# Projection plus identity, with language-biased expert gating and low-rank expert terms

A Trainium2 kernel in raw Bass, and a series of changes to it. Each change is traced through the code, then its result is given.

The kernel first builds a combined weight in the four blocks of `c_plain` from seven block products (`Q_P2` to `Q_P4`), each taken in `HALF` steps with operands split into a high and a low float32r part. It then walks the tokens in pairs of 128-row tiles: the Tensor engine multiplies the split tokens and block sums by the split weights into PSUM, and the Vector and Scalar engines form gate logits, pick the top two experts and move the sums into `rows`. GpSimd prepares the constants and takes part in `lang_bias`, which is added to the gate logits. Engines are ordered only by hand-written semaphores, and dependent small Vector steps go through `link`, which raises `vec` and waits for a count starting at `base`. The Sync queue loads each pair and stores it once counters such as `tails_out`, `a_out` and `d_out` reach that pair; the Scalar queue stores a part of the last one.

## The inputs

The reference program's inputs, by name, type and shape:

~~~text
x: float32 [32, 64, 1024]
itok_B_0_7: int32 [32]
L0_cond_W: float32 [1024, 1024]
L0_cond_Wr: float32 [8, 1024]
L0_cond_A: float32 [8, 16, 1024]
L0_cond_B: float32 [8, 1024, 16]
L0_ffn_W: float32 [1024, 1024]
L0_ffn_b: float32 [1024]
L0_ffn_A: float32 [4, 8, 1024]
L0_ffn_Bm: float32 [4, 1024, 8]
L0_ffn_Wr: float32 [4, 1024]
~~~

## The kernel

This version passes the check below. Parts that the changes do not touch are left out, as marked.

~~~python
import concourse.bass as bass
from concourse import mybir
from contextlib import ExitStack
def adaln_ffn_kernel(nc, part_2, part_1, part_3, part_4, tokens, gate_proj, mix_rows, language, out):
    F32 = mybir.dt.float32
    F32R = mybir.dt.float32r
    I32 = mybir.dt.int32
    U32 = mybir.dt.uint32
    ALU = mybir.AluOpType
    ACT = mybir.ActivationFunctionType
    AX = mybir.AxisListType
    P = 128
    BANK = 512
    D = out.shape[1]
    KC = D // P
    HALF = KC // 2
    TILES = out.shape[0] // P
    PAIRS = TILES // 2
    E1 = 8
    ER1 = gate_proj.shape[2] - E1
    R1 = ER1 // E1
    E2 = 4
    MIX = mix_rows.shape[0]
# ... lines 24 to 26 left out
    LANG_BIAS = 5.0
    HB = part_4.shape[2]
    HZ = D // 2
    HSEC = HB - HZ
    ROWS_A = HALF * P
    MCOLS = 2 * HB
    WIDE = 354
    HTAIL = HB - WIDE
    ZT = HZ - WIDE
    GH = (ER1 + E1) // 2
    NARROW = GH + HTAIL
    GATE_AT = WIDE - GH
    SEC_AT = GH + ZT
    STORED = 3 * P
    CUT = (0, 2 * P, HB)
    WARM_UP = 7
    STEPS_F = 7 * HALF
    RING = 6
    Q_P2, Q_P1, Q_P5, Q_P3, Q_P6, Q_P7, Q_P4 = range(7)
    C22, C11, C12, C21 = range(4)
    B11, B22, B21 = range(3)
    T1, T2, T3, T4 = range(4)
    S2, S1, S3, S4 = range(4)
    S_MADE = {S2: 2, S1: 2, S3: 3, S4: 4}
    S_NO_FIRST = {S2: 1, S1: 2, S3: 3, S4: 4}
    S_NO = {S2: 1, S3: 2, S1: 3, S4: 4}
    BANK_A, BANK_B, BANK_C, BANK_D, BANK_T, BANK_U, BANK_WARM = 3, 0, 1, 2, 4, 7, 7
    BANK_NA, BANK_NB, BANK_NC = 6, 7, 4
    FIRST_BANK = (0, 0, 1, 1)
    SECOND_BANK = (2, 3, 6, 7)
    RT_BANK = 4
    ctx = ExitStack()
    with ctx:
        def sb(name, shape, dt=F32):
            return ctx.enter_context(nc.sbuf_tensor(name, shape, dt))
        def sem(name):
            return ctx.enter_context(nc.semaphore(name))
# ... lines 64 to 68 left out
        with nc.sbuf_tensor("c_plain", [P, 4, HALF, HB], F32) as c_plain:
# ... lines 70 to 95 left out
        with nc.sbuf_tensor("bt_high", [P, KC, P], F32R) as bt_high, \
                nc.sbuf_tensor("bt_low", [P, KC, P], F32R) as bt_low:
            pass
        stage = sb("stage", [P, 2, D])
        IN_W = ROWS_A + P + HB
        with nc.sbuf_tensor("in_1", [P, HALF, IN_W], F32) as in_1, \
                nc.sbuf_tensor("in_2", [P, HALF, IN_W], F32) as in_2, \
                nc.sbuf_tensor("in_3", [P, HALF, 2 * ROWS_A + HB], F32) as in_3, \
                nc.sbuf_tensor("in_4", [P, HALF, HB], F32) as in_4, \
                nc.sbuf_tensor("a_sum", [P, HALF, ROWS_A], F32) as a_sum, \
                nc.sbuf_tensor("a_high", [P, RING, ROWS_A], F32R) as a_high, \
                nc.sbuf_tensor("a_low", [P, RING, ROWS_A], F32R) as a_low, \
                nc.sbuf_tensor("b_high", [P, RING, HB], F32R) as b_high, \
                nc.sbuf_tensor("b_low", [P, RING, HB], F32R) as b_low:
# ... lines 110 to 114 left out
        def block_pair(n, name, highs, lows):
            highs[n] = sb(name + "_high", [P, HALF, WIDE], F32R)
            lows[n] = sb(name + "_low", [P, HALF, WIDE], F32R)
# ... lines 118 to 135 left out
        sums = ctx.enter_context(nc.psum_tensor("sums", [P, 8, BANK], F32))
# ... lines 137 to 149 left out
        A_OF = {Q_P2: a12, Q_P1: a11, Q_P5: s1, Q_P3: s4, Q_P6: s2, Q_P7: s3, Q_P4: a22}
        B_OF = {Q_P2: b21, Q_P1: b11, Q_P5: t1, Q_P3: b22, Q_P6: t2, Q_P7: t3, Q_P4: t4}
        LOW_RANK = {Q_P2: HALF, Q_P1: 0, Q_P5: 0, Q_P3: HALF}
        low_rank_in = {Q_P2: in_2[:, :, ROWS_A + HB:IN_W], Q_P1: in_1[:, :, ROWS_A + HB:IN_W]}
        gate_in = c_plain[:, C12, :, :].rearrange("p k c -> p (k c)")[:, 0:KC * (ER1 + E1)]
        mix_in = c_plain[0:MIX, C12, :, :].rearrange("p k c -> p (k c)")[:, KC * (ER1 + E1):KC * (ER1 + E1) + D]
        c0_sum = c_plain[:, C22, 0, :]
        tn_high = {T1: t_narrow[:, C22, :, 0:NARROW], T2: ct_high[:, 0:HALF, 1, :],
                   T3: t_narrow[:, C11, :, 0:NARROW], T4: t_narrow[:, C12, :, NARROW:2 * NARROW]}
        tn_low = {T1: t_narrow[:, C21, :, 0:NARROW], T2: ct_low[:, 0:HALF, 1, :],
                  T3: t_narrow[:, C12, :, 0:NARROW], T4: t_narrow[:, C22, :, NARROW:2 * NARROW]}
        cn_high = {B11: ct_high[:, 0:HALF, 0, :], B21: ct_high[:, HALF:KC, 0, :], B22: ct_high[:, HALF:KC, 1, :]}
        cn_low = {B11: ct_low[:, 0:HALF, 0, :], B21: ct_low[:, HALF:KC, 0, :], B22: ct_low[:, HALF:KC, 1, :]}
        TN_ORDER = (T1, T3, T2, T4)
        here_1 = [sem(f"here_1_{k}") for k in range(HALF)]
        here_2 = [sem(f"here_2_{k}") for k in range(HALF)]
        here_3 = [sem(f"here_3_{k}") for k in range(HALF)]
        here_4 = [sem(f"here_4_{k}") for k in range(HALF)]
        here_2_first = [sem(f"here_2_first_{i}") for i in range(3)]
        gate_here = sem("gate_here")
        mix_here = sem("mix_here")
        lang_here = sem("lang_here")
        lang_made = sem("lang_made")
        lang_matched = sem("lang_matched")
        ident_made = sem("ident_made")
        mask_made = sem("mask_made")
        expert_made = sem("expert_made")
        first_high = sem("first_high")
        first_b_high = sem("first_b_high")
        first_low = sem("first_low")
        second_a_high = sem("second_a_high")
        second_b_high = sem("second_b_high")
        second_b_low = sem("second_b_low")
        op_a_high = sem("op_a_high")
        op_b_high = sem("op_b_high")
        op_split = sem("op_split")
        f_s1 = sem("f_s1")
        f_s2 = sem("f_s2")
        f_s3 = sem("f_s3")
        f_s4 = sem("f_s4")
        f_t1 = sem("f_t1")
        f_t2 = sem("f_t2")
# ... lines 192 to 279 left out
        c_done = sem("c_done")
        d_done = sem("d_done")
        tails_out = sem("tails_out")
        a_out = sem("a_out")
        b_out = sem("b_out")
        c_out = sem("c_out")
        d_out = sem("d_out")
        stored = [sem("stored_0"), sem("stored_1")]
        stored_a = sem("stored_a")
        ones_made = sem("ones_made")
        s_first = stage[:, :, :].rearrange("p t (h k c) -> p (t h) k c", h=2, c=P)
        def as_f32(t):
            return t.bitcast(F32)
        def bank(n, a=0, b=WIDE):
            return sums[:, n, a:b]
        def narrow_bank(n):
            return sums[:, n, 0:NARROW]
        def tails(a, b):
            return sums[:, BANK_T:BANK_T + 2, 0:2 * NARROW].rearrange("p t (h c) -> p t h c", h=2)[:, :, :, a:b]
        def tail_of_tile(t, a, b):
            return sums[:, BANK_T + t, 0:2 * NARROW].rearrange("p (h c) -> p h c", h=2)[:, :, a:b]
        def z_of(t, a, b):
            return t.rearrange("p (h c) -> p h c", h=2)[:, :, a:b]
        rows_tail = rows[:, :, :].rearrange("p t (h c) -> p t h c", h=2)[:, :, :, WIDE:HZ]
        def wide_at(h):
            return slice(h * HZ, h * HZ + WIDE)
        def row_tile(dt):
            at = (dt + 2) % HALF * P
            return slice(at, at + P)
        def of_step(n):
            return n // HALF, n % HALF
        def row_sums(dt, p, a=0, b=None):
            b = CUT[p + 1] - CUT[p] if b is None else b
            if p == 0:
                return sums[:, FIRST_BANK[dt], dt % 2 * CUT[1] + a:dt % 2 * CUT[1] + b]
            return sums[:, SECOND_BANK[dt], a:b]
        def rt_sums(p, a=0, b=None):
            b = CUT[p + 1] - CUT[p] if b is None else b
            return sums[:, RT_BANK + p, a:b]
        def two_tiles(lower, p):
            if p == 0:
                return sums[:, FIRST_BANK[2 * lower], :].rearrange("p (t c) -> p t c", t=2)
            n = SECOND_BANK[2 * lower]
            return sums[:, n:n + 2, 0:HB - CUT[1]]
        def two_rows(c, lower, p):
            return c_plain[:, c, 2 * lower:2 * lower + 2, CUT[p]:CUT[p + 1]]
        def wide_of(c):
            return c_plain[:, c, :, 0:WIDE]
        def tail_of(c):
            return c_plain[:, c, :, WIDE:HB]
        def tail_part(t, c):
            h = HALF if c in (C21, C22) else 0
            return t[:, h:h + HALF, 1 if c in (C12, C22) else 0, GH:NARROW]
        def narrow_of(c):
            return c_plain[:, c, :, GATE_AT:HB]
        def ut_plain_at(partitions, c, n):
            h, c = divmod(c, P // 2)
            return narrow[partitions, :, h, c:c + n]
        def ut_plain_half(h):
            return narrow[:, :, h, 0:P // 2]
        def half_of(t, h):
            return t[:, :, h * P // 2:(h + 1) * P // 2]
        def stored_at(h):
            return slice(h * HZ, h * HZ + STORED)
        def sync_program(sp):
# ... lines 345 to 350 left out
            for k in range(HALF):
                sp.dma_start(in_3[:, k, :], part_3[k]).then_inc(here_3[k], 16)
            for k in range(HALF):
                sp.dma_start(in_4[:, k, :], part_4[k]).then_inc(here_4[k], 16)
            sp.dma_start(gate_in, gate_proj.rearrange("p k c -> p (k c)")).then_inc(gate_here, 16)
            sp.dma_start(mix_in, mix_rows).then_inc(mix_here, 16)
            sp.dma_start(lang_i[:, :], language).then_inc(lang_here, 16)
            for odd in range(2):
                sp.dma_start(rows[:, odd, :], tokens[odd]).then_inc(x_here[odd], 16)
            def load_pair(j):
                sp.wait_ge(s_made, 4 * j)
                for odd in range(2):
                    sp.wait_ge(x_split[odd], j)
                    sp.dma_start(stage[:, odd, :], tokens[2 * j + odd]).then_inc(x_here[odd], 16)
            def store(j):
                sp.wait_ge(tails_out, j + 1)
                sp.wait_ge(a_out, j + 1)
                sp.wait_ge(c_out, j + 1)
                sp.dma_start(out[bass.ds(2 * j * P, P), :], rows[:, 0, :]).then_inc(stored[0], 16)
                sp.wait_ge(b_out, j + 1)
                sp.wait_ge(d_out, j + 1)
                sp.dma_start(out[bass.ds((2 * j + 1) * P, P), :], rows[:, 1, :]).then_inc(stored[1], 16)
            def store_last(j):
                def block_out(t, h):
                    at = stored_at(h)
                    return sp.dma_start(out[(2 * j + t) * P:(2 * j + t + 1) * P, at], rows[:, t, at])
                def tail_out(t):
                    return sp.dma_start(z_of(out[(2 * j + t) * P:(2 * j + t + 1) * P, :], STORED, HZ),
                                        z_of(rows[:, t, :], STORED, HZ))
                sp.wait_ge(tails_out, j + 1)
                tail_out(0).then_inc(stored[0], 16)
                tail_out(1).then_inc(stored[1], 16)
# ... lines 383 to 402 left out
        def gpsimd_program(pool):
            nc.gpsimd.memset(ident[:, :], 0.0).then_inc(ident_made, 1)
            pool.wait_ge(ident_made, 1)
            nc.gpsimd.affine_select(out=ident[:, :], in_=ident[:, :], compare_op=ALU.not_equal, fill=1.0,
                                    base=0, pattern=[[-1, P]], channel_multiplier=1).then_inc(ident_made, 1)
            nc.gpsimd.iota(expert_no[:, :], pattern=[[1, E1]], base=0, channel_multiplier=0,
                           allow_small_or_imprecise_dtypes=True).then_inc(expert_made, 1)
            nc.gpsimd.memset(mix_is_low[:, :], 0.0).then_inc(mask_made, 1)
            pool.wait_ge(mask_made, 1)
            nc.gpsimd.memset(mix_is_low[2 * ER2:3 * ER2, :], 1.0).then_inc(mask_made, 1)
            pool.wait_ge(mask_made, 2)
            nc.gpsimd.affine_select(out=mix_is_low[:, :], in_=mix_is_low[:, :], compare_op=ALU.not_equal, fill=1.0,
                                    base=-(MIX - 1), pattern=[[0, 1]], channel_multiplier=1).then_inc(mask_made, 1)
            pool.wait_ge(mask_made, 3)
            nc.gpsimd.tensor_scalar(mix_sign[:, :], mix_is_low[:, :], -2.0, 1.0, ALU.mult, ALU.add)\
                .then_inc(mask_made, 1)
            pool.wait_ge(lang_here, 16)
            nc.gpsimd.tensor_copy(lang_f[:, :], lang_i[:, :]).then_inc(lang_made, 1)
            pool.wait_ge(lang_matched, 1)
            nc.gpsimd.tensor_scalar(lang_bias[:, :, :], lang_bias[:, :, :], LANG_BIAS, None, ALU.mult)\
                .then_inc(lang_made, 1)
        def scalar_program(act):
            act.dma_start(in_2[:, 0, ROWS_A:ROWS_A + CUT[1]], part_2[0, :, ROWS_A:ROWS_A + CUT[1]])\
                .then_inc(here_2_first[1], 16)
            act.dma_start(in_2[:, 0, ROWS_A + CUT[1]:IN_W], part_2[0, :, ROWS_A + CUT[1]:IN_W])\
                .then_inc(here_2_first[2], 16)
            def copy(out_, in_):
                return nc.scalar.activation(out_, in_, ACT.Copy)
            act.wait_ge(here_2_first[0], 16)
            copy(a_high[:, 0, 2 * P:ROWS_A], a12[:, 0, 2 * P:ROWS_A]).then_inc(first_high, 1)
            act.wait_ge(here_2[0], 16)
            copy(a_high[:, 0, 0:2 * P], a12[:, 0, 0:2 * P]).then_inc(first_high, 1)
            act.wait_ge(here_2_first[2], 16)
            copy(b_high[:, 0, CUT[1]:HB], b21[:, 0, CUT[1]:HB]).then_inc(first_high, 1)
            copy(bt_high[:, HALF, :], low_rank_in[Q_P2][:, 0, :]).then_inc(first_high, 1)
            def round_step(n):
# ... lines 439 to 445 left out
                elif q == Q_P5:
                    act.wait_ge(f_s1, k + 1)
                    act.wait_ge(f_t1, k + 1)
                elif q == Q_P3:
                    act.wait_ge(f_s4, k + 1)
                    act.wait_ge(here_4[k], 16)
                elif q == Q_P6:
                    act.wait_ge(f_s2, k + 1)
                    act.wait_ge(f_t2, k + 1)
                elif q == Q_P7:
                    act.wait_ge(f_s3, k + 1)
                    act.wait_ge(f_t3, k + 1)
                else:
                    act.wait_ge(f_t4, k + 1)
                ins = copy(a_high[:, n % RING, :], A_OF[q][:, k, :])
                if n == 1:
# ... lines 462 to 467 left out
            def copy_out(q, c):
                for lower in range(2):
                    act.wait_ge(lower_done if lower else upper_done, q + 1)
                    for p in range(2):
                        copy(two_rows(c, lower, p), two_tiles(lower, p)).then_inc(copied_out, 1)
            def round_x(j, odd, x=stage):
                act.wait_ge(x_here[odd], 16 * j + 16)
                copy(st_high[:, odd, :, :].rearrange("p k c -> p (k c)"), x[:, odd, :]).then_inc(x_rounded[odd], 1)
            def round_s(j, n, plain=s_plain):
                act.wait_ge(s_made, 4 * j + S_MADE[n])
                copy(s_high[:, n, :, :], plain[:, n, :, :]).then_inc(s_rounded, 1)
            def round_tail(c):
                copy(tail_part(ct_high, c), tail_of(c)).then_inc(ct_rounded, 1)
            def round_block(n, c):
                copy(cw_high[n][:, :, :], wide_of(c)).then_inc(cw_rounded, 1)
            def round_t(n, c):
                copy(t_high[n][:, :, :], wide_of(c)).then_inc(t_rounded, 1)
# ... lines 485 to 498 left out
            act.wait_ge(gate_here, 16)
            copy(ct_high[:, :, :, 0:GH], gate_in.rearrange("p (k h c) -> p k h c", k=KC, h=2)).then_inc(gate_high, 1)
            round_step(14)
            act.wait_ge(mix_here, 16)
# ... lines 503 to 548 left out
            def round_tn(n, made):
                act.wait_ge(made, 1)
                copy(tn_high[n], narrow_of(C12 if n == T3 else C11)).then_inc(tn_rounded, 1)
            def round_next(j, n, done):
                act.wait_ge(done, j)
                round_s(j, n)
            def pair(j, first=False, second=False, last=False):
# ... lines 556 to 563 left out
                if steady:
                    act.wait_ge(tails_out, j)
                    act.wait_ge(p1n_done, j - 1)
                    copy(narrow[:, 1, 0, :], narrow_bank(BANK_NA)).then_inc(r1n_read, 1)
# ... lines 568 to 605 left out
                act.wait_ge(v_turned, j + 1)
                copy(vt[2 * ER2:3 * ER2, :, :], vt_plain[0:ER2, :, :])
                copy(vt[0:ER2, :, :], vt_plain[0:ER2, :, :]).then_inc(v_rounded, 1)
                if not first and not last:
                    round_next(j + 1, S3, p7_done)
                if not steady:
                    if not first:
                        act.wait_ge(stored[0], 16 * j)
                    act.wait_ge(tails_done, j + 1)
                    copy(rows_tail, tails(GH, SEC_AT)).then_inc(tails_out, 1)
                if not last:
                    act.wait_ge(p4_done, j + 1)
                    round_x(j + 1, 1)
                if not first:
                    act.wait_ge(stored[0], 16 * j)
                act.wait_ge(a_done, j + 1)
                copy(rows[:, 0, wide_at(0)], bank(BANK_A)).then_inc(a_out, 1)
                if first:
                    round_next(j + 1, S2, p6_done)
# ... lines 625 to 632 left out
            act.wait_ge(a_out, PAIRS)
            act.wait_ge(tails_out, PAIRS)
            act.dma_start(out[(TILES - 2) * P:(TILES - 1) * P, stored_at(0)], rows[:, 0, stored_at(0)])\
                .then_inc(stored_a, 16)
        def vector_program(dve):
            dve.wait_ge(ident_made, 2)
            nc.vector.tensor_scalar(vt[3 * ER2:MIX, :, :], ident[3 * ER2:MIX, :].unsqueeze(1).to_broadcast([2, 2, P]),
                                    0.0, 1.0, ALU.mult, ALU.add).then_inc(ones_made, 1)
            def low_part(dst, src, high):
                return nc.vector.tensor_tensor(dst, src, as_f32(high), ALU.subtract)
            def minus(dst, a, b):
                return nc.vector.tensor_tensor(dst, a, b, ALU.subtract)
            dve.wait_ge(here_2_first[1], 16)
            nc.vector.tensor_copy(b_high[:, 0, 0:CUT[1]], b21[:, 0, 0:CUT[1]]).then_inc(first_b_high, 1)
            dve.wait_ge(first_high, 1)
            low_part(a_low[:, 0, 2 * P:ROWS_A], a12[:, 0, 2 * P:ROWS_A], a_high[:, 0, 2 * P:ROWS_A])\
                .then_inc(first_low, 1)
            dve.wait_ge(first_b_high, 1)
            low_part(b_low[:, 0, 0:CUT[1]], b21[:, 0, 0:CUT[1]], b_high[:, 0, 0:CUT[1]]).then_inc(first_low, 1)
            dve.wait_ge(first_high, 2)
            low_part(a_low[:, 0, 0:2 * P], a12[:, 0, 0:2 * P], a_high[:, 0, 0:2 * P]).then_inc(first_low, 1)
            dve.wait_ge(first_high, 3)
            low_part(b_low[:, 0, CUT[1]:HB], b21[:, 0, CUT[1]:HB], b_high[:, 0, CUT[1]:HB]).then_inc(first_low, 1)
            dve.wait_ge(first_high, 4)
            low_part(bt_low[:, HALF, :], low_rank_in[Q_P2][:, 0, :], bt_high[:, HALF, :]).then_inc(op_split, 1)
            def split_step(n):
                q, k = of_step(n)
                dve.wait_ge(op_a_high, n)
                low_part(a_low[:, n % RING, :], A_OF[q][:, k, :], a_high[:, n % RING, :])
                if q in (Q_P2, Q_P1):
                    c = LOW_RANK[q] + k
                    low_part(bt_low[:, c, :], low_rank_in[q][:, k, :], bt_high[:, c, :])
                dve.wait_ge(op_b_high, n - 1)
                low_part(b_low[:, n % RING, :], B_OF[q][:, k, :], b_high[:, n % RING, :]).then_inc(op_split, 1)
            def add_identity(c):
                at = c * HALF * HB
                diagonal = c_plain[:, :, :, :].rearrange("p b k c -> p (b k c)")[:, at:at + HALF * (HB + P)]
                diagonal = diagonal.rearrange("p (k c) -> p k c", c=HB + P)[:, :, 0:P]
                return nc.vector.tensor_tensor(diagonal, diagonal, ident[:, :].unsqueeze(1).to_broadcast([P, HALF, P]),
                                               ALU.add)
            def make_s1_t1(k):
                dve.wait_ge(here_3[k], 16)
                nc.vector.tensor_tensor(s1[:, k, :], a21[:, k, :], a22[:, k, :], ALU.add).then_inc(f_s1, 1)
                minus(t1[:, k, :], b12[:, k, :], b11[:, k, :]).then_inc(f_t1, 1)
            def make_s2(k):
                dve.wait_ge(f_s1, k + 1)
                minus(s2[:, k, :], s1[:, k, :], a11[:, k, :]).then_inc(f_s2, 1)
            def make_s4(k, n=1):
                dve.wait_ge(f_s2, k + n)
                minus(s4[:, k:k + n, :], a12[:, k:k + n, :], s2[:, k:k + n, :]).then_inc(f_s4, n)
            def make_t2(k, n=1):
                for i in range(k, k + n):
                    dve.wait_ge(here_4[i], 16)
                dve.wait_ge(f_t1, k + n)
                minus(t2[:, k:k + n, :], b22[:, k:k + n, :], t1[:, k:k + n, :]).then_inc(f_t2, n)
            def make_s3():
                dve.wait_ge(f_s1, HALF)
                minus(s3, a11, a21).then_inc(f_s3, HALF)
            def make_t3():
                dve.wait_ge(f_t1, HALF)
                minus(t3, b22, b12).then_inc(f_t3, HALF)
            def make_t4():
                dve.wait_ge(f_t2, HALF)
                minus(t4, b21, t2).then_inc(f_t4, HALF)
            def add_out(q, c, lower, onto):
                if lower:
                    dve.wait_ge(stepped, (q + 1) * HALF)
                else:
                    dve.wait_ge(upper_done, q + 1)
                for p in range(2):
                    nc.vector.tensor_tensor(two_rows(c, lower, p), two_tiles(lower, p), two_rows(onto, lower, p),
                                            ALU.add).then_inc(added_out, 1)
            def split_x(j, odd, x=stage):
                dve.wait_ge(x_rounded[odd], j + 1)
                low_part(st_low[:, odd, :, :].rearrange("p k c -> p (k c)"), x[:, odd, :],
                         st_high[:, odd, :, :].rearrange("p k c -> p (k c)")).then_inc(x_split[odd], 1)
            def split_s(j, n, plain=s_plain, no=S_NO):
                dve.wait_ge(s_rounded, 4 * j + no[n])
                low_part(s_low[:, n, :, :], plain[:, n, :, :], s_high[:, n, :, :]).then_inc(s_split, 1)
            TAIL_ORDER = (C11, C12, C22, C21)
            def add_s(j, n, plain, x=stage):
                def block_of(odd, h):
                    return x[:, odd, h * HALF * P:(h + 1) * HALF * P]
                def s_of(n):
                    return plain[:, n, :, :].rearrange("p k c -> p (k c)")
                if n == S1:
# ... lines 719 to 721 left out
                    dve.wait_ge(x_here[1], 16 * j + 16)
                    nc.vector.tensor_tensor(s_of(S1), block_of(1, 0), block_of(1, 1), ALU.add).then_inc(s1_made, 1)
                elif n == S2:
                    dve.wait_ge(s1_made, j + 1)
                    minus(s_of(S2), s_of(S1), block_of(0, 0)).then_inc(s_made, 2)
                elif n == S3:
                    minus(s_of(S3), block_of(0, 0), block_of(1, 0)).then_inc(s_made, 1)
                else:
                    dve.wait_ge(s_made, 4 * j + 2)
                    minus(s_of(S4), block_of(0, 1), s_of(S2)).then_inc(s_made, 1)
            MADE = (S1, S2, S3, S4)
            def split_tail(c):
                dve.wait_ge(ct_rounded, TAIL_ORDER.index(c) + 1)
                low_part(tail_part(ct_low, c), tail_of(c), tail_part(ct_high, c)).then_inc(ct_split, 1)
            def split_block(n, c):
                dve.wait_ge(cw_rounded, n + 1)
                low_part(cw_low[n][:, :, :], wide_of(c), cw_high[n][:, :, :]).then_inc(cw_split, 1)
            def split_t(n, c):
                dve.wait_ge(t_rounded, n + 1)
                low_part(t_low[n][:, :, :], wide_of(c), t_high[n][:, :, :]).then_inc(t_split, 1)
            def make_t(dst, a, b, made):
                minus(wide_of(dst), wide_of(a), wide_of(b)).then_inc(made, 1)
            dve.wait_ge(here_2[1], 16)
            nc.vector.tensor_copy(b_high[:, 1, :], b21[:, 1, :]).then_inc(second_b_high, 1)
            dve.wait_ge(second_b_high, 1)
            low_part(b_low[:, 1, :], b21[:, 1, :], b_high[:, 1, :]).then_inc(second_b_low, 1)
            dve.wait_ge(op_a_high, 1)
            low_part(a_low[:, 1, :], a12[:, 1, :], a_high[:, 1, :])
            low_part(bt_low[:, HALF + 1, :], low_rank_in[Q_P2][:, 1, :], bt_high[:, HALF + 1, :]).then_inc(op_split, 1)
            for n in range(2, 8):
                split_step(n)
            make_s1_t1(0)
            make_s1_t1(1)
            split_step(8)
            make_s1_t1(2)
            split_step(9)
            make_s1_t1(3)
            split_step(10)
            for k in range(3):
                make_s2(k)
            make_s4(0)
            split_step(11)
            make_s2(3)
            make_s4(1, 3)
            make_t2(0)
            dve.wait_ge(rt_read, 1)
            dve.wait_ge(stepped, (Q_P1 + 1) * HALF)
            nc.vector.tensor_tensor(c0_sum[:, 0:CUT[1]], rt_sums(0), c0_sum[:, 0:CUT[1]], ALU.add).then_inc(c0_added, 1)
            nc.vector.tensor_tensor(c0_sum[:, CUT[1]:HB], rt_sums(1), c0_sum[:, CUT[1]:HB], ALU.add)\
                .then_inc(c0_added, 1)
            make_t2(1)
            dve.wait_ge(c0_rounded, 1)
            low_part(c0_low[:, 0, :], c0_sum, c0_high[:, 0, :]).then_inc(c0_split, 1)
            split_step(12)
            make_t2(2, 2)
            split_step(13)
            make_s3()
            dve.wait_ge(gate_high, 1)
            low_part(ct_low[:, :, :, 0:GH], gate_in.rearrange("p (k h c) -> p k h c", k=KC, h=2),
                     ct_high[:, :, :, 0:GH]).then_inc(gate_split, 1)
            split_step(14)
            dve.wait_ge(copied_out, 4 * (Q_P1 + 1))
            nc.vector.tensor_tensor(c_plain[:, C11, :, :], c_plain[:, C11, :, :], c_plain[:, C21, :, :], ALU.add)\
                .then_inc(c11_made, 1)
            dve.wait_ge(c11_made, 1)
            add_identity(C11).then_inc(c11_made, 1)
            dve.wait_ge(mix_high, 1)
            dve.wait_ge(mask_made, 4)
            nc.vector.tensor_scalar(mix_in, mix_in, mix_is_low[0:MIX, 0:1], None, ALU.mult).then_inc(mix_masked, 1)
            dve.wait_ge(mix_masked, 1)
            nc.vector.scalar_tensor_tensor(out=mix[:, :], in0=as_f32(mix[:, :]), scalar=mix_sign[0:MIX, 0:1],
                                           in1=mix_in, op0=ALU.mult, op1=ALU.add).then_inc(mix_split, 1)
            split_step(15)
            make_t3()
            dve.wait_ge(lang_made, 1)
            dve.wait_ge(expert_made, 1)
            nc.vector.tensor_tensor(lang_bias[:, :, :], lang_f[:, :].unsqueeze(2).to_broadcast([P, TILES, E1]),
                                    expert_no[:, :].unsqueeze(1).to_broadcast([P, TILES, E1]),
                                    ALU.is_equal).then_inc(lang_matched, 1)
            split_tail(C11)
            split_step(16)
            make_t4()
            for n in range(17, 20):
                split_step(n)
            dve.wait_ge(copied_out, 4 * (Q_P5 + 1))
            add_identity(C22).then_inc(ident_added, 1)
            dve.wait_ge(stepped, (Q_P3 + 1) * HALF)
            for n in MADE:
                add_s(0, n, s_first, rows)
            dve.wait_ge(c0_rounded, 2)
            low_part(c0_low[:, 1, 0:CUT[1]], rt_sums(0), c0_high[:, 1, 0:CUT[1]])
# ... lines 813 to 849 left out
            def make_tn(dst, a, b, made):
                minus(narrow_of(dst), narrow_of(a), narrow_of(b)).then_inc(made, 1)
            def split_tn(n):
                dve.wait_ge(tn_rounded, TN_ORDER.index(n) + 1)
                low_part(tn_low[n], narrow_of(C12 if n == T3 else C11), tn_high[n]).then_inc(tn_split, 1)
            def add_sums(dst, n, onto):
                return nc.vector.tensor_tensor(dst, n, onto, ALU.add)
            STEPS = 10
            BLOCK = 32
            def turn_u(j):
                dve.wait_ge(u_ready, j + 1)
                for h in range(2):
                    for q in range(h * P // BLOCK // 2, (h + 1) * P // BLOCK // 2):
                        rows_at = slice(q * BLOCK, (q + 1) * BLOCK)
                        for i in range(P // BLOCK):
                            at = slice(i * BLOCK, (i + 1) * BLOCK)
                            ins = nc.vector.transpose(ut_plain_at(at, q * BLOCK, BLOCK), u[rows_at, :, at])
                    ins.then_inc((u_half_turned, u_turned)[h], 1)
            def pair(j, first=False, second=False, last=False):
                steady = not first and not second
                turning = steady and not last
                base = STEPS * j
                step = [0]
                def link(ins):
                    step[0] += 1
                    ins.then_inc(vec, 1)
                    dve.wait_ge(vec, base + step[0])
                def next_s(n):
                    if not last:
                        add_s(j + 1, n, s_plain)
                if not first:
# ... lines 881 to 894 left out
                if steady:
# ... lines 896 to 907 left out
                    add_sums(narrow[:, 0, 1, :], narrow_bank(BANK_NC), narrow[:, 0, 1, :]).then_inc(n12_out, 1)
                    dve.wait_ge(n11_out, j - 1)
                    dve.wait_ge(r22n_read, j - 1)
                    dve.wait_ge(n21_out, j - 1)
                    dve.wait_ge(n12_out, j - 1)
                    gate_logits = narrow[:, :, :, GH - E1 // 2:GH]
                else:
                    dve.wait_ge(narrow_ready, j + 1)
                    gate_logits = tails(GH - E1 // 2, GH)
                if first:
                    dve.wait_ge(lang_made, 2)
                link(nc.vector.tensor_tensor(
                    logits[:, :, :].rearrange("p t (h e) -> p t h e", h=2), gate_logits,
                    lang_bias[:, bass.ds(2 * j, 2), :].rearrange("p t (h e) -> p t h e", h=2), ALU.add))
                dve.sem_inc(carried, 1)
                nc.vector.max(top[:, 0, :], logits[:, 0, :])
                link(nc.vector.max(top[:, 1, :], logits[:, 1, :]))
                dve.sem_inc(carried, 1)
                nc.vector.max_index(top_at[:, 0, :], top[:, 0, :], logits[:, 0, :])
                nc.vector.max_index(top_at[:, 1, :], top[:, 1, :], logits[:, 1, :]).then_inc(top_ready, 1)
                dve.wait_ge(top_ready, j + 1)
                link(nc.vector.tensor_copy(top_at_f[:, :, :], top_at[:, :, 0:2]))
                dve.wait_ge(pair_exp_ready, j + 1)
                link(nc.vector.tensor_scalar(pair_half[:, :], pair_exp[:, :], 0.5, 0.5, ALU.mult, ALU.add))
                nc.vector.reciprocal(pair_scale[:, :], pair_half[:, :])
                nc.vector.tensor_scalar(gate_second[:, 0, :], expert_no[:, :], top_at_f[:, 0, 1:2],
                                        pair_exp[:, 0:1], ALU.is_equal, ALU.mult)
                link(nc.vector.tensor_scalar(gate_second[:, 1, :], expert_no[:, :], top_at_f[:, 1, 1:2],
                                             pair_exp[:, 1:2], ALU.is_equal, ALU.mult))
# ... lines 937 to 941 left out
                HE = E1 // 2
# ... lines 943 to 954 left out
                def add_u3():
                    if not first:
                        dve.wait_ge(stored[1], 16 * j)
                    dve.wait_ge(p7_done, j + 1)
                    add_sums(rows[:, 1, wide_at(1)], bank(BANK_B), rows[:, 1, wide_at(0)]).then_inc(u3_read, 1)
                def add_r22():
                    dve.wait_ge(u3_read, j + 1)
                    dve.wait_ge(p5_done, j + 1)
                    add_sums(rows[:, 1, wide_at(1)], bank(BANK_C), rows[:, 1, wide_at(1)]).then_inc(r22_read, 1)
# ... lines 964 to 1027 left out
                    split_x(j + 1, 0)
                if first:
                    next_s(S1)
                    next_s(S2)
                if second:
                    split_s(j + 1, S2)
                if steady:
                    dve.wait_ge(tails_done, j + 1)
                    add_sums(rows_tail, tails(GH, SEC_AT), narrow[:, :, :, GH:SEC_AT]).then_inc(tails_out, 1)
                if second:
                    split_s(j + 1, S3)
                if first:
                    next_s(S3)
                    next_s(S4)
                dve.wait_ge(r22_read, j + 1)
                dve.wait_ge(d_done, j + 1)
                add_sums(rows[:, 1, wide_at(1)], bank(BANK_D), rows[:, 1, wide_at(1)]).then_inc(d_out, 1)
                dve.wait_ge(b_done, j + 1)
                add_sums(rows[:, 1, wide_at(0)], bank(BANK_B), rows[:, 1, wide_at(0)]).then_inc(b_out, 1)
# ... lines 1047 to 1061 left out
        def tensor_program(pe):
            def mm(out_, lhs, rhs, start=False, stop=False):
                return nc.tensor.matmul(out_, lhs, rhs, start=start, stop=stop, skip_group_check=True)
            def pe_loop(start, end):
                return nc.Fori(start, end, engines=(mybir.EngineType.PE,), hint_back_edge=True)
            HH, HL, LH = range(3)
# ... lines 1068 to 1071 left out
            BEGINS = (Q_P2, Q_P1, Q_P6)
            RT_BEGINS = (Q_P2, Q_P1)
            def rows_product(n, dt, p, kind):
                q, k = of_step(n)
                lhs = (a_high, a_high, a_low)[kind]
                rhs = (b_high, b_low, b_high)[kind]
                return mm(row_sums(dt, p), lhs[:, n % RING, row_tile(dt)], rhs[:, n % RING, CUT[p]:CUT[p + 1]],
                          start=q in BEGINS and k == 0 and kind == HH and (p == 1 or dt % 2 == 0))
            def tiles_product(n, lower, p):
                for kind in (HH, HL, LH):
                    for dt in (2 * lower, 2 * lower + 1):
                        last = rows_product(n, dt, p, kind)
                return last
# ... lines 1085 to 1121 left out
            for n in range(2, STEPS_F):
# ... lines 1123 to 1136 left out
                if q in LOW_RANK:
                    if k == 0 and q in (Q_P1, Q_P5):
                        pe.wait_ge(*((rt_read, 1) if q == Q_P1 else (c0_added, 2)))
                    last = low_rank_product(n)
                last.then_inc(stepped, 1)
# ... lines 1142 to 1144 left out
            def tail(odd, chunks):
                for k in chunks:
                    for kind in (HH, HL, LH):
                        lhs = (st_high, st_high, st_low)[kind]
                        rhs = (ct_high, ct_low, ct_high)[kind]
                        last = mm(tail_of_tile(odd, 0, NARROW), lhs[:, odd, k, :], rhs[:, k, :, :],
                                  start=k == 0 and kind == HH, stop=k == KC - 1 and kind == LH)
                return last
# ... lines 1153 to 1160 left out
            def of_x(n, odd, h, b_high, b_low, fresh):
                return wide(n, st_high, st_low, (odd, h * HALF), b_high, b_low, fresh)
            def of_s(n, s, b_high, b_low, fresh):
                return wide(n, s_high, s_low, (s, 0), b_high, b_low, fresh)
# ... lines 1165 to 1172 left out
            def narrow_of_x(n, odd, h, b_high, b_low, fresh):
                return narrow_product(n, st_high, st_low, (odd, h * HALF), b_high, b_low, fresh)
            def narrow_of_s(n, s, b_high, b_low, fresh):
                return narrow_product(n, s_high, s_low, (s, 0), b_high, b_low, fresh)
            def lora(n, t, h, fresh=False):
                for i, (lhs, rhs) in enumerate(((ut_high, c0_high), (ut_high, c0_low), (ut_low, c0_high))):
                    last = mm(bank(n), lhs[:, t, :], rhs[:, h, 0:WIDE], start=fresh and i == 0)
                return last
            def lora_tail(t, fresh):
                for i, (lhs, rhs) in enumerate(((ut_high, c0_high), (ut_high, c0_low), (ut_low, c0_high))):
                    last = mm(tail_of_tile(t, GH, NARROW), lhs[:, t, :], rhs[:, :, WIDE:HB], start=fresh and i == 0)
                return last
            def mixed(n, t, h):
                return mm(bank(n), vt[:, t, :], mix[:, wide_at(h)])
            def mixed_tails(j):
                pe.wait_ge(vt_ready, j + 1)
                for t in range(2):
                    last = mm(tail_of_tile(t, GH, SEC_AT), vt[:, t, :], z_of(mix[:, :], WIDE, HZ))
                last.then_inc(tails_done, 1)
            def product_5(j, first=False):
                if first:
                    pe.wait_ge(t_split, T1 + 1)
                pe.wait_ge(s_split, 4 * j + (S_NO_FIRST if first else S_NO)[S1])
                if not first:
                    pe.wait_ge(c_out, j)
                of_s(BANK_C, S1, t_high[T1], t_low[T1], True).then_inc(p5_done, 1)
            def narrow_products(j):
# ... lines 1200 to 1207 left out
                narrow_of_s(BANK_NB, S3, tn_high[T3], tn_low[T3], False).then_inc(p7n_done, 1)
                pe.wait_ge(tails_out, j)
                pe.wait_ge(s_split, 4 * j + S_NO[S1])
                narrow_of_s(BANK_NC, S1, tn_high[T1], tn_low[T1], True).then_inc(p5n_done, 1)
# ... lines 1212 to 1216 left out
            def product_3(j):
                pe.wait_ge(s_split, 4 * j + 4)
                pe.wait_ge(r22_read, j + 1)
                of_s(BANK_C, S4, cw_high[B22], cw_low[B22], False).then_inc(p3_done, 1)
            def pair(j, first=False, second=False, last=False):
# ... lines 1222 to 1235 left out
                else:
                    pe.wait_ge(tails_out, j)
                    pe.wait_ge(x_split[0], j + 1)
                    tail(0, range(KC))
# ... lines 1240 to 1255 left out
                def turn_u():
                    pe.wait_ge(u_ready, j + 1)
                    for t in range(2):
                        last = nc.tensor.transpose(ut_psum[:, t, :], u[:, t, :], ident[:, :])
                    last.then_inc(u_turned, 1)
                def small_y():
                    pe.wait_ge(ut_low_ready, j + 1)
                    for t in range(2):
                        last = lora_tail(t, steady)
                    last.then_inc(y_small_ready, 1)
# ... lines 1266 to 1321 left out
        def last_stores(sp):
            sp.wait_ge(stored_a, 16)
            sp.wait_ge(stored[0], 16 * (PAIRS + 1))
            sp.wait_ge(stored[1], 16 * (PAIRS + 2))
        last_stores(nc.sync)
def kernel(**inputs):
# ... lines 1328 to 1330 left out
    P = 128
    x = np.asarray(inputs["x"])
    batch, seq, D = x.shape
    KC = D // P
    H = D // 2
# ... lines 1336 to 1344 left out
    def chunks(*parts):
        return np.concatenate(parts, axis=1).reshape(H // P, P, -1)
    def turned(block):
        return np.roll(block, 2 * P, axis=1)
# ... lines 1349 to 1363 left out
    args = [nc.dram_tensor(n, a.shape, mybir.dt.from_np(a.dtype), kind="ExternalInput").ap()
            for n, a in arrays.items()]
    out = nc.dram_tensor("out", (tokens, D), mybir.dt.float32, kind="ExternalOutput").ap()
# ... lines 1367 to 1370 left out
~~~

## The check

Each version is built for the chip and then run in the instruction-level simulator with its race detector on. The run must end, and the outputs must be finite and agree with the reference within bounds. A version can fail by a data race (a PSUM bank conflict among them), a semaphore race, a deadlock, NaN or inf, wrong values, a read of memory that it has not written, or a refusal by the build. The simulator fills memory that was never written with NaN and refuses most reads of bytes that still belong to an earlier tile.

## Change 1, to the kernel above

~~~diff
--- before.py
+++ after.py
@@ -914,8 +914,6 @@
                 else:
                     dve.wait_ge(narrow_ready, j + 1)
                     gate_logits = tails(GH - E1 // 2, GH)
-                if first:
-                    dve.wait_ge(lang_made, 2)
                 link(nc.vector.tensor_tensor(
                     logits[:, :, :].rearrange("p t (h e) -> p t h e", h=2), gate_logits,
                     lang_bias[:, bass.ds(2 * j, 2), :].rearrange("p t (h e) -> p t h e", h=2), ALU.add))
~~~

The change removes the Vector engine's wait for `lang_made` to reach 2 ahead of the first pair's addition of `lang_bias` into `logits`. Two things are to be checked: whether GpSimd's scaling of `lang_bias` by `LANG_BIAS` is complete before that addition reads it, and whether `narrow_ready` or another remaining wait on the Vector engine orders it after GpSimd's second increment of `lang_made`.

GpSimd scales `lang_bias` in place after `pool.wait_ge(lang_matched, 1)`, and that semaphore is raised by the Vector engine's own `ALU.is_equal` instruction. The scaling reports its end through the second `.then_inc(lang_made, 1)`. The Vector engine's remaining wait, `dve.wait_ge(lang_made, 1)`, stands ahead of the comparison and is met by the first increment, which belongs to the copy into `lang_f`. It covers nothing of the scaling.

`dve.wait_ge(narrow_ready, j + 1)` guards `tails(GH - E1 // 2, GH)`, the gate columns in PSUM. The products in `tail` read `st_high`, `st_low`, `ct_high` and `ct_low`; `lang_bias` is no operand of theirs. The waits on `ident_made`, `mask_made` and `expert_made` name GpSimd instructions that precede the scaling.

The architecture page of the Trainium skill says that engines run in parallel and synchronize only through semaphores. The first pair's addition into `logits` therefore reads `lang_bias` while GpSimd may still be rewriting it, so a language bias of 1 can enter instead of 5.

Verdict: it fails with a data race.

Result: the version failed with a data race.

~~~text
RaceCondition: Single-core race (core 0)
READ(lang_bias) without proper synchronization with prior op WRITE(lang_bias) which is Pool instruction #14, but this READ is only synchronized with Pool instructions through #13.
Prior Instruction I-170 :  PL TensorScalarPtr wait:S[lang_matched]>=1 out=[dt.float32@lang_bias_set:[[128, 128], [1, 128]]] in=[dt.float32@lang_bias_set:[[128, 128], [1, 128]], 5] op0=AluOpType.mult reverse0=False op1=AluOpType.bypass reverse1=False apply_transpose=False is_tensor_scalar_addr=False is_scalar_tensor_tensor=False is_tensor_tensor_scan=False negate_second_output=False  update:S[lang_made]++1
[cut]
~~~

## Change 2, to the kernel above

~~~diff
--- before.py
+++ after.py
@@ -793,11 +793,17 @@
                                            in1=mix_in, op0=ALU.mult, op1=ALU.add).then_inc(mix_split, 1)
             split_step(15)
             make_t3()
-            dve.wait_ge(lang_made, 1)
+            dve.wait_ge(lang_here, 16)
             dve.wait_ge(expert_made, 1)
+            nc.vector.tensor_copy(lang_f[:, :], lang_i[:, :]).then_inc(vec, 1)
+            dve.wait_ge(vec, 1)
             nc.vector.tensor_tensor(lang_bias[:, :, :], lang_f[:, :].unsqueeze(2).to_broadcast([P, TILES, E1]),
                                     expert_no[:, :].unsqueeze(1).to_broadcast([P, TILES, E1]),
-                                    ALU.is_equal).then_inc(lang_matched, 1)
+                                    ALU.is_equal).then_inc(vec, 1)
+            dve.wait_ge(vec, 2)
+            nc.vector.tensor_scalar(lang_bias[:, :, :], lang_bias[:, :, :], LANG_BIAS, None, ALU.mult)\
+                .then_inc(vec, 1)
+            VEC_START = 3
             split_tail(C11)
             split_step(16)
             make_t4()
~~~

The change computes `lang_f` and the scaled `lang_bias` on the Vector engine, counts those steps on `vec`, and defines `VEC_START`. Two things are to be checked: whether the remaining waits on `lang_matched` and `lang_made` in `gpsimd_program` and `pair` can all be met, and whether the targets that `link` builds from `base` count the three earlier increments of `vec`.

The comparison now ends in `.then_inc(vec, 1)`, so its increment of `lang_matched` is gone while GpSimd keeps `pool.wait_ge(lang_matched, 1)`. GpSimd stops there with `lang_made` at 1, and `dve.wait_ge(lang_made, 2)` in the first pair asks for 2. That is a deadlock, but it lies in `pair`.

`base` is still `STEPS * j`. The first `link` waits for 1 when `vec` already holds 3, so its wait holds nothing back. This fault also lies in `pair`.

Setup breaks earlier. GpSimd still runs `tensor_copy(lang_f[:, :], lang_i[:, :])` after `lang_here` reaches 16. The Vector engine now writes all of `lang_f` after that same count and `dve.wait_ge(expert_made, 1)`. `expert_made` comes from the `iota`, ahead of GpSimd's copy, as do the four `mask_made` increments. The replaced `dve.wait_ge(lang_made, 1)` was the line that named the copy. Two engines thus write `lang_f` unordered. Both store the same converted values, but the check counts any data race as a failure.

Verdict: it fails with a data race.

Result: the version failed with a data race.

~~~text
RaceCondition: Single-core race (core 0)
WRITE(lang_f) without proper synchronization with prior op WRITE(lang_f) which is Pool instruction #13, but this WRITE is only synchronized with Pool instructions through #12.
Prior Instruction I-168 :  PL TensorCopy wait:S[lang_here]>=16 out=[dt.float32@lang_f_set:[[16, 128], [1, 16]]] in=[dt.int32@lang_i_set:[[16, 128], [1, 16]]]  update:S[lang_made]++1
Current Instruction I-694 : DVE TensorCopy wait:S[expert_made]>=1 out=[dt.float32@lang_f_set:[[16, 128], [1, 16]]] in=[dt.int32@lang_i_set:[[16, 128], [1, 16]]]  update:S[vec]++1
~~~

## Change 3, to the kernel above

~~~diff
--- before.py
+++ after.py
@@ -169,8 +169,6 @@
         gate_here = sem("gate_here")
         mix_here = sem("mix_here")
         lang_here = sem("lang_here")
-        lang_made = sem("lang_made")
-        lang_matched = sem("lang_matched")
         ident_made = sem("ident_made")
         mask_made = sem("mask_made")
         expert_made = sem("expert_made")
@@ -286,6 +284,7 @@
         d_out = sem("d_out")
         stored = [sem("stored_0"), sem("stored_1")]
         stored_a = sem("stored_a")
+        tails_copied = sem("tails_copied")
         ones_made = sem("ones_made")
         s_first = stage[:, :, :].rearrange("p t (h k c) -> p (t h) k c", h=2, c=P)
         def as_f32(t):
@@ -416,11 +415,6 @@
             pool.wait_ge(mask_made, 3)
             nc.gpsimd.tensor_scalar(mix_sign[:, :], mix_is_low[:, :], -2.0, 1.0, ALU.mult, ALU.add)\
                 .then_inc(mask_made, 1)
-            pool.wait_ge(lang_here, 16)
-            nc.gpsimd.tensor_copy(lang_f[:, :], lang_i[:, :]).then_inc(lang_made, 1)
-            pool.wait_ge(lang_matched, 1)
-            nc.gpsimd.tensor_scalar(lang_bias[:, :, :], lang_bias[:, :, :], LANG_BIAS, None, ALU.mult)\
-                .then_inc(lang_made, 1)
         def scalar_program(act):
             act.dma_start(in_2[:, 0, ROWS_A:ROWS_A + CUT[1]], part_2[0, :, ROWS_A:ROWS_A + CUT[1]])\
                 .then_inc(here_2_first[1], 16)
@@ -612,7 +606,7 @@
                     if not first:
                         act.wait_ge(stored[0], 16 * j)
                     act.wait_ge(tails_done, j + 1)
-                    copy(rows_tail, tails(GH, SEC_AT)).then_inc(tails_out, 1)
+                    copy(rows_tail, tails(GH, SEC_AT)).then_inc(tails_copied, 1)
                 if not last:
                     act.wait_ge(p4_done, j + 1)
                     round_x(j + 1, 1)
@@ -665,11 +659,11 @@
                 dve.wait_ge(op_b_high, n - 1)
                 low_part(b_low[:, n % RING, :], B_OF[q][:, k, :], b_high[:, n % RING, :]).then_inc(op_split, 1)
             def add_identity(c):
-                at = c * HALF * HB
-                diagonal = c_plain[:, :, :, :].rearrange("p b k c -> p (b k c)")[:, at:at + HALF * (HB + P)]
-                diagonal = diagonal.rearrange("p (k c) -> p k c", c=HB + P)[:, :, 0:P]
-                return nc.vector.tensor_tensor(diagonal, diagonal, ident[:, :].unsqueeze(1).to_broadcast([P, HALF, P]),
-                                               ALU.add)
+                diagonal = c_plain[:, c, :, :].rearrange("p k c -> p (k c)")
+                first = diagonal[:, 0:(HALF - 1) * (HB + P)].rearrange("p (k c) -> p k c", c=HB + P)[:, :, 0:P]
+                last = diagonal[:, (HALF - 1) * (HB + P):(HALF - 1) * (HB + P) + P]
+                nc.vector.tensor_tensor(first, first, ident[:, :].unsqueeze(1).to_broadcast([P, HALF - 1, P]), ALU.add)
+                return nc.vector.tensor_tensor(last, last, ident[:, :], ALU.add)
             def make_s1_t1(k):
                 dve.wait_ge(here_3[k], 16)
                 nc.vector.tensor_tensor(s1[:, k, :], a21[:, k, :], a22[:, k, :], ALU.add).then_inc(f_s1, 1)
@@ -793,11 +787,17 @@
                                            in1=mix_in, op0=ALU.mult, op1=ALU.add).then_inc(mix_split, 1)
             split_step(15)
             make_t3()
-            dve.wait_ge(lang_made, 1)
+            dve.wait_ge(lang_here, 16)
             dve.wait_ge(expert_made, 1)
+            nc.vector.tensor_copy(lang_f[:, :], lang_i[:, :]).then_inc(vec, 1)
+            dve.wait_ge(vec, 1)
             nc.vector.tensor_tensor(lang_bias[:, :, :], lang_f[:, :].unsqueeze(2).to_broadcast([P, TILES, E1]),
                                     expert_no[:, :].unsqueeze(1).to_broadcast([P, TILES, E1]),
-                                    ALU.is_equal).then_inc(lang_matched, 1)
+                                    ALU.is_equal).then_inc(vec, 1)
+            dve.wait_ge(vec, 2)
+            nc.vector.tensor_scalar(lang_bias[:, :, :], lang_bias[:, :, :], LANG_BIAS, None, ALU.mult)\
+                .then_inc(vec, 1)
+            VEC_START = 3
             split_tail(C11)
             split_step(16)
             make_t4()
@@ -868,7 +868,7 @@
             def pair(j, first=False, second=False, last=False):
                 steady = not first and not second
                 turning = steady and not last
-                base = STEPS * j
+                base = STEPS * j + VEC_START
                 step = [0]
                 def link(ins):
                     step[0] += 1
@@ -914,8 +914,6 @@
                 else:
                     dve.wait_ge(narrow_ready, j + 1)
                     gate_logits = tails(GH - E1 // 2, GH)
-                if first:
-                    dve.wait_ge(lang_made, 2)
                 link(nc.vector.tensor_tensor(
                     logits[:, :, :].rearrange("p t (h e) -> p t h e", h=2), gate_logits,
                     lang_bias[:, bass.ds(2 * j, 2), :].rearrange("p t (h e) -> p t h e", h=2), ALU.add))
@@ -1034,6 +1032,9 @@
                 if steady:
                     dve.wait_ge(tails_done, j + 1)
                     add_sums(rows_tail, tails(GH, SEC_AT), narrow[:, :, :, GH:SEC_AT]).then_inc(tails_out, 1)
+                else:
+                    dve.wait_ge(tails_copied, j + 1)
+                    dve.sem_inc(tails_out, 1)
                 if second:
                     split_s(j + 1, S3)
                 if first:
~~~

The change moves the `lang_bias` work to the Vector engine, offsets `base` by `VEC_START`, splits `add_identity` into two additions, and has the Vector engine raise `tails_out` after `tails_copied`. Two things are to be checked: whether each `link` wait counts the three setup increments of `vec`, and whether the `tails_copied` wait is always met and `tails_out` follows the copy into `rows_tail`.

In setup `vec` rises three times: for the copy into `lang_f`, the comparison and the scaling, with `dve.wait_ge(vec, 1)` and `dve.wait_ge(vec, 2)` between them. With `VEC_START = 3`, link k of pair j waits for 10j + 3 + k, and 10j + 3 + k − 1 increments come before it. Only its own instruction completes the count. The scaling also precedes the `add_s` sum for `S1`, whose `s1_made` the `S2` sum waits for; the VectorE page says a semaphore or an intervening operation ends same-engine staleness, so `logits` reads the scaled `lang_bias`.

The Scalar copy into `rows_tail` raises `tails_copied` on completion in the two pairs that are not steady, giving 1 and 2. The Vector branch waits for j + 1, that is 1 and 2, and then raises `tails_out`. The copy needs `tails_done` of its pair and, in the second pair, `stored[0]` at 16, which the first pair's `tails_out` allows. In the second pair the Scalar rounding of `S3` for the next pair stands ahead of the copy; the Vector engine makes that sum ahead of the new wait, since `split_s(j + 1, S3)` right behind the wait already needed the rounding. No circle forms, and `tails_out` follows the copy.

The split `add_identity` touches columns k(HB + P) onward, the same diagonal, and the caller's increment rides on the second addition, behind the first on a strict FIFO queue.

Verdict: it passes the check.

Result: the version passed the check.

## Change 4, on top of change 3

~~~diff
--- before.py
+++ after.py
@@ -43,7 +43,7 @@
     STEPS_F = 7 * HALF
     RING = 6
     Q_P2, Q_P1, Q_P5, Q_P3, Q_P6, Q_P7, Q_P4 = range(7)
-    C22, C11, C12, C21 = range(4)
+    C21, C11, C12, C22 = range(4)
     B11, B22, B21 = range(3)
     T1, T2, T3, T4 = range(4)
     S2, S1, S3, S4 = range(4)
@@ -671,23 +671,23 @@
             def make_s2(k):
                 dve.wait_ge(f_s1, k + 1)
                 minus(s2[:, k, :], s1[:, k, :], a11[:, k, :]).then_inc(f_s2, 1)
-            def make_s4(k, n=1):
-                dve.wait_ge(f_s2, k + n)
-                minus(s4[:, k:k + n, :], a12[:, k:k + n, :], s2[:, k:k + n, :]).then_inc(f_s4, n)
-            def make_t2(k, n=1):
-                for i in range(k, k + n):
-                    dve.wait_ge(here_4[i], 16)
-                dve.wait_ge(f_t1, k + n)
-                minus(t2[:, k:k + n, :], b22[:, k:k + n, :], t1[:, k:k + n, :]).then_inc(f_t2, n)
-            def make_s3():
-                dve.wait_ge(f_s1, HALF)
-                minus(s3, a11, a21).then_inc(f_s3, HALF)
-            def make_t3():
-                dve.wait_ge(f_t1, HALF)
-                minus(t3, b22, b12).then_inc(f_t3, HALF)
-            def make_t4():
-                dve.wait_ge(f_t2, HALF)
-                minus(t4, b21, t2).then_inc(f_t4, HALF)
+            def make_s4(k):
+                dve.wait_ge(f_s2, k + 1)
+                minus(s4[:, k, :], a12[:, k, :], s2[:, k, :]).then_inc(f_s4, 1)
+            def make_t2(k):
+                dve.wait_ge(here_4[k], 16)
+                dve.wait_ge(f_t1, k + 1)
+                minus(t2[:, k, :], b22[:, k, :], t1[:, k, :]).then_inc(f_t2, 1)
+            def make_s3(k):
+                dve.wait_ge(f_s1, k + 1)
+                minus(s3[:, k, :], a11[:, k, :], a21[:, k, :]).then_inc(f_s3, 1)
+            def make_t3(k):
+                dve.wait_ge(here_4[k], 16)
+                dve.wait_ge(f_t1, k + 1)
+                minus(t3[:, k, :], b22[:, k, :], b12[:, k, :]).then_inc(f_t3, 1)
+            def make_t4(k):
+                dve.wait_ge(f_t2, k + 1)
+                minus(t4[:, k, :], b21[:, k, :], t2[:, k, :]).then_inc(f_t4, 1)
             def add_out(q, c, lower, onto):
                 if lower:
                     dve.wait_ge(stepped, (q + 1) * HALF)
@@ -756,7 +756,8 @@
             make_s4(0)
             split_step(11)
             make_s2(3)
-            make_s4(1, 3)
+            for k in range(1, HALF):
+                make_s4(k)
             make_t2(0)
             dve.wait_ge(rt_read, 1)
             dve.wait_ge(stepped, (Q_P1 + 1) * HALF)
@@ -767,9 +768,11 @@
             dve.wait_ge(c0_rounded, 1)
             low_part(c0_low[:, 0, :], c0_sum, c0_high[:, 0, :]).then_inc(c0_split, 1)
             split_step(12)
-            make_t2(2, 2)
+            make_t2(2)
+            make_t2(3)
             split_step(13)
-            make_s3()
+            for k in range(HALF):
+                make_s3(k)
             dve.wait_ge(gate_high, 1)
             low_part(ct_low[:, :, :, 0:GH], gate_in.rearrange("p (k h c) -> p k h c", k=KC, h=2),
                      ct_high[:, :, :, 0:GH]).then_inc(gate_split, 1)
@@ -786,7 +789,8 @@
             nc.vector.scalar_tensor_tensor(out=mix[:, :], in0=as_f32(mix[:, :]), scalar=mix_sign[0:MIX, 0:1],
                                            in1=mix_in, op0=ALU.mult, op1=ALU.add).then_inc(mix_split, 1)
             split_step(15)
-            make_t3()
+            for k in range(HALF):
+                make_t3(k)
             dve.wait_ge(lang_here, 16)
             dve.wait_ge(expert_made, 1)
             nc.vector.tensor_copy(lang_f[:, :], lang_i[:, :]).then_inc(vec, 1)
@@ -800,7 +804,8 @@
             VEC_START = 3
             split_tail(C11)
             split_step(16)
-            make_t4()
+            for k in range(HALF):
+                make_t4(k)
             for n in range(17, 20):
                 split_step(n)
             dve.wait_ge(copied_out, 4 * (Q_P5 + 1))
@@ -868,7 +873,7 @@
             def pair(j, first=False, second=False, last=False):
                 steady = not first and not second
                 turning = steady and not last
-                base = STEPS * j + VEC_START
+                base = STEPS * j
                 step = [0]
                 def link(ins):
                     step[0] += 1
~~~

The change exchanges the indices `C21` and `C22`, makes the `s4`, `t2`, `s3`, `t3` and `t4` operands one chunk at a time, and sets `base` to `STEPS * j`. Two things are to be checked: whether every block of `c_plain`, `c0_sum` included, occupies free memory at its new index, and whether each `link` wait on `vec` covers the instruction it follows.

`C21` becomes 0 and `C22` becomes 3, so the four names still pick four distinct blocks of `c_plain`. `c0_sum` follows `C22` to block 3, while `gate_in` and `mix_in` stay cut from `C12` and the early sums use `C11` and `C21`. In `add_identity` the slice `last` ends at 3(HB + P) + P = 3HB + 4P. `HB` is at least `HZ`, which is 4P, so this stays within the block's 4HB elements. The blocks keep apart.

The setup still raises `vec` three times, and its own `dve.wait_ge(vec, 2)` has passed before any pair begins. `base` is now `STEPS * j`, so the first pair's first `link`, around the addition into `logits`, waits for 0 + 1. That count was reached in setup, before the addition was issued.

Next on the queue, behind `dve.sem_inc(carried, 1)`, stands `nc.vector.max(top[:, 0, :], logits[:, 0, :])`. The VectorE page says that the drain does not make a same-engine read after write safe without a semaphore. `max` reads `logits` while the addition may still be in flight.

Verdict: it fails with a data race.

Result: the version failed with a data race.

~~~text
RaceCondition: Single-core race (core 0)
READ(logits) without proper synchronization with prior op WRITE(logits) which is DVE instruction #153, but this READ is only synchronized with DVE instructions through #146.
Prior Instruction I-847 : DVE TensorTensor wait:S[narrow_ready]>=1 out=[dt.float32@logits_set:[[16, 128], [1, 16]]] in=[dt.float32@sums_set+2112:[[4096, 128], [512, 2], [244, 2], [1, 4]], dt.float32@lang_bias_set:[[128, 128], [1, 16]]] op=AluOpType.add  update:S[vec]++1
Current Instruction I-850 : DVE Max out=[dt.float32@top_set:[[16, 128], [1, 8]]] in=[dt.float32@logits_set:[[16, 128], [1, 8]]] 
~~~

## Change 5, on top of change 3

~~~diff
--- before.py
+++ after.py
@@ -169,6 +169,8 @@
         gate_here = sem("gate_here")
         mix_here = sem("mix_here")
         lang_here = sem("lang_here")
+        lang_made = sem("lang_made")
+        lang_matched = sem("lang_matched")
         ident_made = sem("ident_made")
         mask_made = sem("mask_made")
         expert_made = sem("expert_made")
@@ -284,7 +286,6 @@
         d_out = sem("d_out")
         stored = [sem("stored_0"), sem("stored_1")]
         stored_a = sem("stored_a")
-        tails_copied = sem("tails_copied")
         ones_made = sem("ones_made")
         s_first = stage[:, :, :].rearrange("p t (h k c) -> p (t h) k c", h=2, c=P)
         def as_f32(t):
@@ -606,7 +607,7 @@
                     if not first:
                         act.wait_ge(stored[0], 16 * j)
                     act.wait_ge(tails_done, j + 1)
-                    copy(rows_tail, tails(GH, SEC_AT)).then_inc(tails_copied, 1)
+                    copy(rows_tail, tails(GH, SEC_AT)).then_inc(tails_out, 1)
                 if not last:
                     act.wait_ge(p4_done, j + 1)
                     round_x(j + 1, 1)
@@ -659,11 +660,11 @@
                 dve.wait_ge(op_b_high, n - 1)
                 low_part(b_low[:, n % RING, :], B_OF[q][:, k, :], b_high[:, n % RING, :]).then_inc(op_split, 1)
             def add_identity(c):
-                diagonal = c_plain[:, c, :, :].rearrange("p k c -> p (k c)")
-                first = diagonal[:, 0:(HALF - 1) * (HB + P)].rearrange("p (k c) -> p k c", c=HB + P)[:, :, 0:P]
-                last = diagonal[:, (HALF - 1) * (HB + P):(HALF - 1) * (HB + P) + P]
-                nc.vector.tensor_tensor(first, first, ident[:, :].unsqueeze(1).to_broadcast([P, HALF - 1, P]), ALU.add)
-                return nc.vector.tensor_tensor(last, last, ident[:, :], ALU.add)
+                at = c * HALF * HB
+                diagonal = c_plain[:, :, :, :].rearrange("p b k c -> p (b k c)")[:, at:at + HALF * (HB + P)]
+                diagonal = diagonal.rearrange("p (k c) -> p k c", c=HB + P)[:, :, 0:P]
+                return nc.vector.tensor_tensor(diagonal, diagonal, ident[:, :].unsqueeze(1).to_broadcast([P, HALF, P]),
+                                               ALU.add)
             def make_s1_t1(k):
                 dve.wait_ge(here_3[k], 16)
                 nc.vector.tensor_tensor(s1[:, k, :], a21[:, k, :], a22[:, k, :], ALU.add).then_inc(f_s1, 1)
@@ -1032,9 +1033,6 @@
                 if steady:
                     dve.wait_ge(tails_done, j + 1)
                     add_sums(rows_tail, tails(GH, SEC_AT), narrow[:, :, :, GH:SEC_AT]).then_inc(tails_out, 1)
-                else:
-                    dve.wait_ge(tails_copied, j + 1)
-                    dve.sem_inc(tails_out, 1)
                 if second:
                     split_s(j + 1, S3)
                 if first:
~~~

The change restores the single-instruction `add_identity`, has the Scalar engine's copy raise `tails_out` directly in the first two pairs, and declares `lang_made` and `lang_matched` again. Two things are to be checked: whether the `diagonal` slice stays inside `c_plain` for both `C11` and `C22`, and whether increments of `tails_out` from the Scalar and Vector engines arrive in an order that every waiter can rely on.

With `C22` = 0 and `C11` = 1, `at` is 0 or 4HB (`HALF` is 4), and the slice takes 4(HB + P) elements. It runs 4P past its block, but for `C11` it ends at 8HB + 4P, inside the 16HB of `c_plain`. After `[:, :, 0:P]` the last column reached is 3HB + 4P, and `HB` is at least `HZ` = 4P, so only the block's own diagonal is written.

`tails_out` gets one increment per pair: from the Scalar copy in pairs 0 and 1, both on one in-order queue, and from the Vector `add_sums` in steady pairs. Before that `add_sums`, the Vector engine has issued `add_r22`, because `dve.wait_ge(r22_read, j + 1)` follows with nothing else between in a steady pair. `add_r22` waits for `u3_read`, and `add_u3` waits for `stored[1]` at 16j.

For pair 2 that is 32, which needs the second store of `store(1)`, issued after `sp.wait_ge(tails_out, j + 1)` saw 2. The Vector increment to 3 therefore follows both Scalar ones, and waits for j, j + 1 or `PAIRS` count whole pairs.

Verdict: it passes the check.

Result: the version passed the check.

## Change 6, on top of change 3

~~~diff
--- before.py
+++ after.py
@@ -43,7 +43,7 @@
     STEPS_F = 7 * HALF
     RING = 6
     Q_P2, Q_P1, Q_P5, Q_P3, Q_P6, Q_P7, Q_P4 = range(7)
-    C22, C11, C12, C21 = range(4)
+    C21, C11, C12, C22 = range(4)
     B11, B22, B21 = range(3)
     T1, T2, T3, T4 = range(4)
     S2, S1, S3, S4 = range(4)
@@ -868,7 +868,7 @@
             def pair(j, first=False, second=False, last=False):
                 steady = not first and not second
                 turning = steady and not last
-                base = STEPS * j + VEC_START
+                base = STEPS * j
                 step = [0]
                 def link(ins):
                     step[0] += 1
~~~

The change exchanges the indices `C21` and `C22` and sets `base` in the Vector engine's `pair` to `STEPS * j`, without `VEC_START`. Two things are to be checked: whether `c0_sum` and the other views of `c_plain` occupy free memory at their new indices, and whether every `link` wait on `vec` is met only after the instruction it follows has finished.

The names `C21`, `C11`, `C12`, `C22` now stand for 0, 1, 2, 3, still one block each of the four in `c_plain`. `c0_sum` is `c_plain[:, C22, 0, :]` and lies in block 3. `gate_in` and `mix_in` remain in block 2, and the sum that forms `C11` reads blocks 1 and 0. `add_identity(C22)` takes its views from `c_plain[:, c, :, :]`, so at index 3 it cannot pass the end of the tensor. In the printed lines the exchange is consistent.

`link` adds 1 to `step[0]`, attaches `.then_inc(vec, 1)` and waits for `base + step[0]`. Setup has given `vec` three increments, for `lang_f`, the comparison and the scaling, yet `base` starts at 0 in the first pair. Link k waits for k, a count reached as soon as link k − 3 (for the first three, setup) has finished, so no wait covers its own instruction.

The first victim is `logits`. The addition writes it, the wait for 1 passes at once, and `nc.vector.max(top[:, 0, :], logits[:, 0, :])` reads it next on the same engine. The VectorE page states that such a read can return stale data without a semaphore.

Verdict: it fails with a data race.

Result: the version failed with a data race.

~~~text
RaceCondition: Single-core race (core 0)
READ(logits) without proper synchronization with prior op WRITE(logits) which is DVE instruction #141, but this READ is only synchronized with DVE instructions through #134.
Prior Instruction I-819 : DVE TensorTensor wait:S[narrow_ready]>=1 out=[dt.float32@logits_set:[[16, 128], [1, 16]]] in=[dt.float32@sums_set+2112:[[4096, 128], [512, 2], [244, 2], [1, 4]], dt.float32@lang_bias_set:[[128, 128], [1, 16]]] op=AluOpType.add  update:S[vec]++1
Current Instruction I-822 : DVE Max out=[dt.float32@top_set:[[16, 128], [1, 8]]] in=[dt.float32@logits_set:[[16, 128], [1, 8]]] 
~~~

## Change 7, on top of change 5

~~~diff
--- before.py
+++ after.py
@@ -169,8 +169,6 @@
         gate_here = sem("gate_here")
         mix_here = sem("mix_here")
         lang_here = sem("lang_here")
-        lang_made = sem("lang_made")
-        lang_matched = sem("lang_matched")
         ident_made = sem("ident_made")
         mask_made = sem("mask_made")
         expert_made = sem("expert_made")
@@ -869,7 +867,7 @@
             def pair(j, first=False, second=False, last=False):
                 steady = not first and not second
                 turning = steady and not last
-                base = STEPS * j + VEC_START
+                base = STEPS * j
                 step = [0]
                 def link(ins):
                     step[0] += 1
~~~

The change drops the declarations of `lang_made` and `lang_matched` and sets `base` in the Vector engine's `pair` to `STEPS * j`, without `VEC_START`. Two things are to be checked: whether no engine's program still names `lang_made` or `lang_matched`, and whether each `link` wait, given the increments of `vec` made during setup, holds the next instruction until the linked one has finished.

The printed kernel used the two semaphores in six places: two increments of `lang_made` and the wait on `lang_matched` in `gpsimd_program`, and in `vector_program` the waits for `lang_made` at 1 and 2 and the increment of `lang_matched`. The version it starts from has all six removed, with the work in `vector_program` under `vec`. Its two declarations had no user, so dropping them changes no order.

`vec` receives one increment each from the copy into `lang_f`, the comparison and the scaling, and reaches 3 in setup. With `base = STEPS * j`, the first link of pair j waits for 10j + 1, while 10j + 3 increments precede it. In the first pair that is a wait for 1 with 3 present.

The linked instruction is the addition that writes `logits`. Its wait lets the queue go on immediately to `nc.vector.max(top[:, 0, :], logits[:, 0, :])`; the `carried` increment between them waits for nothing. The VectorE page says the pipeline drain is no data-visibility fence, so `max` can take `logits` values that the addition has not yet stored.

Verdict: it fails with a data race.

Result: the version failed with a data race.

~~~text
RaceCondition: Single-core race (core 0)
READ(logits) without proper synchronization with prior op WRITE(logits) which is DVE instruction #139, but this READ is only synchronized with DVE instructions through #132.
Prior Instruction I-817 : DVE TensorTensor wait:S[narrow_ready]>=1 out=[dt.float32@logits_set:[[16, 128], [1, 16]]] in=[dt.float32@sums_set+2112:[[4096, 128], [512, 2], [244, 2], [1, 4]], dt.float32@lang_bias_set:[[128, 128], [1, 16]]] op=AluOpType.add  update:S[vec]++1
Current Instruction I-820 : DVE Max out=[dt.float32@top_set:[[16, 128], [1, 8]]] in=[dt.float32@logits_set:[[16, 128], [1, 8]]] 
~~~
